# Simplified hand-offs between engines: the copies of turned tiles before the expert stage, the schedule of the first q/k projections, and the place of the last attention-sum update

A Trainium2 kernel in raw Bass, reviewed for correctness before it was run.

## The reference

~~~python
import numpy as np
import jax
import jax.numpy as jnp
def _softmax(x, axis=-1):
    return jax.nn.softmax(x, axis=axis)
def _gelu(x):
    return jax.nn.gelu(x, approximate=True)
def _silu(x):
    return jax.nn.silu(x)
def _sigmoid(x):
    return jax.nn.sigmoid(x)
def _layernorm(x, axis=-1, eps=1e-05):
    m = jnp.mean(x, axis=axis, keepdims=True)
    v = jnp.var(x, axis=axis, keepdims=True)
    return (x - m) / jnp.sqrt(v + eps)
def _scatter_add(tgt, idx, src, axis=0):
    return tgt.at[idx].add(src)
def _segment_sum(src, seg, n):
    return jax.ops.segment_sum(src, seg, n)
kernel_name = 'mk_adj_ffn_d2_adj_r2_f9a2c1'
def setup_inputs(seed: int=0):
    np.random.seed(seed)
    _w = jnp.asarray
    def _rec_inputs():
        import jax
        import jax.numpy as jnp
        _gk = jax.random.key(seed)
        x = -0.0002928 + 1 * jax.random.normal(jax.random.fold_in(_gk, 1), (1354, 256), jnp.float32)
        _a = jax.random.bernoulli(jax.random.fold_in(_gk, 2), 0.00295421, (1354, 1354))
        _a = jnp.logical_or(_a, jnp.eye(1354, dtype=bool))
        _af = _a.astype(jnp.float32)
        _af = _af * jax.random.uniform(jax.random.fold_in(_gk, 3), (1354, 1354), jnp.float32, 0.05, 1)
        adj = _af
        return (x, adj)
    x, adj = _rec_inputs()
    def _L0_gnn_setup():
        import jax, jax.numpy as jnp
        import numpy as np
        N = 4096
        DIN = 256
        DOUT = 256
        TAU = 1.0
        EPS = 1e-08
        NORM_EPS = 1e-08
        key = jax.random.key(seed)
        k1, k2, k3 = jax.random.split(key, 3)
        x = jax.random.normal(k1, (N, DIN), dtype=jnp.float32)
        adj = jax.random.uniform(k2, (N, N), dtype=jnp.float32)
        limit = float(np.sqrt(6.0 / (DIN + DOUT)))
        weight = jax.random.uniform(k3, (DIN, DOUT), dtype=jnp.float32, minval=-limit, maxval=limit)
        bias = jnp.zeros((DOUT,), dtype=jnp.float32)
        return {'x': x, 'adj': adj, 'weight': weight, 'bias': bias}
    _L0_gnn_all = _L0_gnn_setup()
    _L0_gnn_in = {k: v for k, v in _L0_gnn_all.items() if k in ('weight', 'bias')}
    del _L0_gnn_all
    def _L0_ffn_setup():
        import jax, jax.numpy as jnp
        import numpy as np
        B, S, H, E, K, DF, SH = (8, 2048, 256, 8, 2, 128, 256)
        key = jax.random.key(seed)
        ks = jax.random.split(key, 10)
        n = lambda i, shape, sc: jax.random.normal(ks[i], shape, jnp.float32) * sc
        return {'hidden_states': n(0, (B, S, H), 1.0), 'gate_w': n(1, (E, H), 0.05), 'w1': n(2, (E, H, DF), 0.05), 'b1': n(3, (E, DF), 0.01), 'w2': n(4, (E, DF, H), 0.05), 'b2': n(5, (E, H), 0.01), 'sw1': n(6, (H, SH), 0.05), 'sb1': n(7, (SH,), 0.01), 'sw2': n(8, (SH, H), 0.05), 'sb2': n(9, (H,), 0.01)}
    _L0_ffn_all = _L0_ffn_setup()
    _L0_ffn_in = {k: v for k, v in _L0_ffn_all.items() if k in ('gate_w', 'w1', 'b1', 'w2', 'b2', 'sw1', 'sb1', 'sw2', 'sb2')}
    del _L0_ffn_all
    def _L1_gnn_setup():
        import jax, jax.numpy as jnp
        import numpy as np
        N = 2048
        D_IN = 256
        D_OUT = 256
        key = jax.random.key(seed)
        k1, k2, k3 = jax.random.split(key, 3)
        X = jax.random.normal(k1, (N, D_IN), dtype=jnp.float32)
        A = jax.random.uniform(k2, (N, N), dtype=jnp.float32)
        W = jax.random.normal(k3, (D_OUT, D_IN), dtype=jnp.float32) * (1.0 / np.sqrt(D_IN))
        return {'X': X, 'A': A, 'W': W}
    _L1_gnn_all = _L1_gnn_setup()
    _L1_gnn_in = {k: v for k, v in _L1_gnn_all.items() if k in ('W',)}
    del _L1_gnn_all
    def _L1_ffn_setup():
        import jax, jax.numpy as jnp
        import numpy as np
        D, NH, HID, E = (256, 8, 1024, 8)
        EPS = 1e-05
        def _layernorm(x, g, b):
            mu = jnp.mean(x, axis=-1, keepdims=True)
            var = jnp.mean(jnp.square(x - mu), axis=-1, keepdims=True)
            return (x - mu) * jax.lax.rsqrt(var + EPS) * g + b
        key = jax.random.key(seed)
        ks = jax.random.split(key, 20)
        s = 0.02
        inp = {'x': jax.random.normal(ks[0], (4, 512, D), jnp.float32), 'Wq': jax.random.normal(ks[1], (D, D), jnp.float32) * s, 'bq': jnp.zeros((D,), jnp.float32), 'Wk': jax.random.normal(ks[2], (D, D), jnp.float32) * s, 'bk': jnp.zeros((D,), jnp.float32), 'Wv': jax.random.normal(ks[3], (D, D), jnp.float32) * s, 'bv': jnp.zeros((D,), jnp.float32), 'Wo': jax.random.normal(ks[4], (D, D), jnp.float32) * s, 'bo': jnp.zeros((D,), jnp.float32), 'g1': jnp.ones((D,), jnp.float32), 'beta1': jnp.zeros((D,), jnp.float32), 'g2': jnp.ones((D,), jnp.float32), 'beta2': jnp.zeros((D,), jnp.float32), 'Wg': jax.random.normal(ks[5], (D, E), jnp.float32) * s, 'bg': jnp.zeros((E,), jnp.float32), 'W1': jax.random.normal(ks[6], (E, D, HID), jnp.float32) * s, 'b1': jnp.zeros((E, HID), jnp.float32), 'W2': jax.random.normal(ks[7], (E, HID, D), jnp.float32) * s, 'b2': jnp.zeros((E, D), jnp.float32)}
        return inp
    _L1_ffn_all = _L1_ffn_setup()
    _L1_ffn_in = {k: v for k, v in _L1_ffn_all.items() if k in ('Wq', 'bq', 'Wk', 'bk', 'Wv', 'bv', 'Wo', 'bo', 'g1', 'beta1', 'g2', 'beta2', 'Wg', 'bg', 'W1', 'b1', 'W2', 'b2')}
    del _L1_ffn_all
    return {'x': x, 'adj': adj, 'L0_gnn_weight': _L0_gnn_in['weight'], 'L0_gnn_bias': _L0_gnn_in['bias'], 'L0_ffn_gate_w': _L0_ffn_in['gate_w'], 'L0_ffn_w1': _L0_ffn_in['w1'], 'L0_ffn_b1': _L0_ffn_in['b1'], 'L0_ffn_w2': _L0_ffn_in['w2'], 'L0_ffn_b2': _L0_ffn_in['b2'], 'L0_ffn_sw1': _L0_ffn_in['sw1'], 'L0_ffn_sb1': _L0_ffn_in['sb1'], 'L0_ffn_sw2': _L0_ffn_in['sw2'], 'L0_ffn_sb2': _L0_ffn_in['sb2'], 'L1_gnn_W': _L1_gnn_in['W'], 'L1_ffn_Wq': _L1_ffn_in['Wq'], 'L1_ffn_bq': _L1_ffn_in['bq'], 'L1_ffn_Wk': _L1_ffn_in['Wk'], 'L1_ffn_bk': _L1_ffn_in['bk'], 'L1_ffn_Wv': _L1_ffn_in['Wv'], 'L1_ffn_bv': _L1_ffn_in['bv'], 'L1_ffn_Wo': _L1_ffn_in['Wo'], 'L1_ffn_bo': _L1_ffn_in['bo'], 'L1_ffn_g1': _L1_ffn_in['g1'], 'L1_ffn_beta1': _L1_ffn_in['beta1'], 'L1_ffn_g2': _L1_ffn_in['g2'], 'L1_ffn_beta2': _L1_ffn_in['beta2'], 'L1_ffn_Wg': _L1_ffn_in['Wg'], 'L1_ffn_bg': _L1_ffn_in['bg'], 'L1_ffn_W1': _L1_ffn_in['W1'], 'L1_ffn_b1': _L1_ffn_in['b1'], 'L1_ffn_W2': _L1_ffn_in['W2'], 'L1_ffn_b2': _L1_ffn_in['b2']}
def reference(x, adj, L0_gnn_weight, L0_gnn_bias, L0_ffn_gate_w, L0_ffn_w1, L0_ffn_b1, L0_ffn_w2, L0_ffn_b2, L0_ffn_sw1, L0_ffn_sb1, L0_ffn_sw2, L0_ffn_sb2, L1_gnn_W, L1_ffn_Wq, L1_ffn_bq, L1_ffn_Wk, L1_ffn_bk, L1_ffn_Wv, L1_ffn_bv, L1_ffn_Wo, L1_ffn_bo, L1_ffn_g1, L1_ffn_beta1, L1_ffn_g2, L1_ffn_beta2, L1_ffn_Wg, L1_ffn_bg, L1_ffn_W1, L1_ffn_b1, L1_ffn_W2, L1_ffn_b2):
    import jax
    import jax.numpy as jnp
    def _L0_gnn_ref(x, adj, weight, bias):
        import jax, jax.numpy as jnp
        import numpy as np
        N = 4096
        DIN = 256
        DOUT = 256
        TAU = 1.0
        EPS = 1e-08
        NORM_EPS = 1e-08
        h = x @ weight
        norm = jnp.linalg.norm(h, axis=1, keepdims=True)
        h_norm = h / jnp.maximum(norm, NORM_EPS)
        sim = h_norm @ h_norm.T
        attn_logits = sim / TAU + jnp.log(adj + EPS)
        attn = jax.nn.softmax(attn_logits, axis=1)
        out = attn @ h + bias
        return out
    def _L0_ffn_ref(hidden_states, gate_w, w1, b1, w2, b2, sw1, sb1, sw2, sb2):
        import jax, jax.numpy as jnp
        import numpy as np
        B, S, H, E, K, DF, SH = (8, 2048, 256, 8, 2, 128, 256)
        x = hidden_states
        xf = x.reshape(-1, x.shape[-1])
        T = xf.shape[0]
        scores = jax.nn.softmax(xf @ gate_w.T, axis=-1)
        topk_w, topk_i = jax.lax.top_k(scores, K)
        topk_w = topk_w / (topk_w.sum(-1, keepdims=True) + 1e-20)
        combine = jnp.zeros((T, E), xf.dtype).at[jnp.arange(T)[:, None], topk_i].add(topk_w)
        h1 = jax.nn.relu(jnp.einsum('th,ehf->tef', xf, w1) + b1)
        eo = jnp.einsum('tef,efh->teh', h1, w2) + b2
        y = jnp.einsum('te,teh->th', combine, eo)
        shared = jax.nn.relu(xf @ sw1 + sb1) @ sw2 + sb2
        return (y + shared).reshape(x.shape)
    def _L1_gnn_ref(X, A, W):
        import jax, jax.numpy as jnp
        import numpy as np
        N = 2048
        D_IN = 256
        D_OUT = 256
        A2 = A + jnp.eye(A.shape[0], dtype=A.dtype)
        dscale = jnp.diagonal(A2) ** (-0.5)
        temp = A2 @ X @ W.T
        A_norm = dscale[:, None] * A2 * dscale[None, :]
        return jax.nn.relu(A_norm @ temp)
    def _L1_ffn_ref(x, Wq, bq, Wk, bk, Wv, bv, Wo, bo, g1, beta1, g2, beta2, Wg, bg, W1, b1, W2, b2):
        import jax, jax.numpy as jnp
        import numpy as np
        D, NH, HID, E = (256, 8, 1024, 8)
        EPS = 1e-05
        def _layernorm(x, g, b):
            mu = jnp.mean(x, axis=-1, keepdims=True)
            var = jnp.mean(jnp.square(x - mu), axis=-1, keepdims=True)
            return (x - mu) * jax.lax.rsqrt(var + EPS) * g + b
        B, S, _ = x.shape
        dh = D // NH
        q = (x @ Wq + bq).reshape(B, S, NH, dh)
        k = (x @ Wk + bk).reshape(B, S, NH, dh)
        v = (x @ Wv + bv).reshape(B, S, NH, dh)
        scores = jnp.einsum('bqhd,bkhd->bhqk', q, k) / jnp.sqrt(jnp.float32(dh)).astype(x.dtype)
        attn = jax.nn.softmax(scores, axis=-1)
        ctx = jnp.einsum('bhqk,bkhd->bqhd', attn, v).reshape(B, S, D)
        sa = ctx @ Wo + bo
        x = _layernorm(x + sa, g1, beta1)
        t = x.reshape(-1, D)
        logits = t @ Wg + bg
        idx = jnp.argmax(logits, axis=-1)
        h = jax.nn.gelu(jnp.einsum('td,edh->teh', t, W1) + b1, approximate=False)
        y = jnp.einsum('teh,ehd->ted', h, W2) + b2
        onehot = jax.nn.one_hot(idx, E, dtype=t.dtype)
        moe = jnp.einsum('ted,te->td', y, onehot).reshape(B, S, D)
        return _layernorm(x + moe, g2, beta2)
    x = x + _L0_gnn_ref(_layernorm(x, axis=-1), adj, L0_gnn_weight, L0_gnn_bias)
    x = x + _L0_ffn_ref(_layernorm(x, axis=-1)[None], L0_ffn_gate_w, L0_ffn_w1, L0_ffn_b1, L0_ffn_w2, L0_ffn_b2, L0_ffn_sw1, L0_ffn_sb1, L0_ffn_sw2, L0_ffn_sb2)[0]
    x = x + _L1_gnn_ref(_layernorm(x, axis=-1), adj, L1_gnn_W)
    x = x + _L1_ffn_ref(_layernorm(x, axis=-1)[None], L1_ffn_Wq, L1_ffn_bq, L1_ffn_Wk, L1_ffn_bk, L1_ffn_Wv, L1_ffn_bv, L1_ffn_Wo, L1_ffn_bo, L1_ffn_g1, L1_ffn_beta1, L1_ffn_g2, L1_ffn_beta2, L1_ffn_Wg, L1_ffn_bg, L1_ffn_W1, L1_ffn_b1, L1_ffn_W2, L1_ffn_b2)[0]
    return x
_drawn_inputs = setup_inputs
def setup_inputs(seed=0):
    import zlib
    import numpy as np
    out = dict(_drawn_inputs(seed))
    spreads = {'L0_gnn_bias': (0.0, 0.1),
     'L1_ffn_bq': (0.0, 0.8),
     'L1_ffn_bk': (0.0, 0.8),
     'L1_ffn_bv': (0.0, 0.8),
     'L1_ffn_bo': (0.0, 0.283),
     'L1_ffn_g1': (1.0, 0.2),
     'L1_ffn_beta1': (0.0, 0.286),
     'L1_ffn_g2': (1.0, 0.2),
     'L1_ffn_beta2': (0.0, 0.323),
     'L1_ffn_bg': (0.0, 0.344),
     'L1_ffn_b1': (0.0, 0.8),
     'L1_ffn_b2': (0.0, 0.328)}
    factors = {'L0_ffn_b1': 8.0,
     'L0_ffn_b2': 6.813,
     'L0_ffn_sb1': 7.669,
     'L0_ffn_sb2': 3.026,
     'L1_ffn_Wq': 8.0,
     'L1_ffn_Wk': 8.0,
     'L1_ffn_Wv': 5.309,
     'L1_ffn_Wo': 3.714}
    for name, (base, spread) in spreads.items():
        noise = np.random.default_rng([zlib.crc32(name.encode()), seed]).standard_normal(out[name].shape)
        drawn = base * np.exp(spread * noise) if base else spread * noise
        out[name] = jnp.asarray(drawn.astype(out[name].dtype))
    for name, factor in factors.items():
        out[name] = (out[name] * factor).astype(out[name].dtype)
    return out
~~~

## The kernel before

This version passed the check below.

Parts that the change does not touch are left out, as marked.

~~~python
import numpy as np
import concourse.bass as bass
from concourse import mybir
from contextlib import ExitStack
F32 = mybir.dt.float32
F32R = mybir.dt.float32r
BF16 = mybir.dt.bfloat16
I32 = mybir.dt.int32
U32 = mybir.dt.uint32
ALU = mybir.AluOpType
ACT = mybir.ActivationFunctionType
AX = mybir.AxisListType
P = 128
R = 1354
D = 256
H2 = D // P
T = (R + P - 1) // P
LAST = R - (T - 1) * P
NC = 3
CW = 452
RW = NC * CW
G = (T + 1) // 2
E0, F0, S0 = 8, 128, 256
HEADS, DH = 8, 32
PAIRS = HEADS // 2
KA = 3 * DH
E1, HID = 8, 1024
FC = HID // P
SLOTS = (R + E1 * (P - 1)) // P
BLOB = 2 * H2 * HID + FC + D
NORM_EPS = 1e-8
LN_EPS = 1e-5
# ... lines 33 to 38 left out
def build(nc, x, adjT, w_gnn, b_gnn, gate_wT, w1, b1T, w2, b2, sw1, sb1T, sw2, sb2, w_gnn1T,
          wq, bqT, wk, bkT, wv, bv, wo, bo, g1, beta1, g2, beta2, wg, bg, blob, out):
    ctx = ExitStack()
    with ctx:
        def sb(name, shape, dt=F32):
            return ctx.enter_context(nc.sbuf_tensor(name, shape, dt))
        def sem(name):
            return ctx.enter_context(nc.semaphore(name))
        def shared(home, name, shape):
            with nc.sbuf_tensor(name, shape, F32) as plain:
                pass
            return plain, home.enter_context(nc.sbuf_tensor(f"{name}_r", shape, F32R))
        ps = ctx.enter_context(nc.psum_tensor("ps", [P, 8, 512], F32))
# ... lines 52 to 67 left out
        with ExitStack() as first:
            hn, hn_r = shared(first, "hn", [P, T, D])
            w_gnn_s, w_gnn_lo = shared(first, "w_gnn_s", [P, H2, D])
            b_gnn_s = first.enter_context(nc.sbuf_tensor("b_gnn_s", [P, D], F32))
# ... lines 72 to 75 left out
        def sbp(name, shape, dt=F32):
            return phase.enter_context(nc.sbuf_tensor(name, shape, dt))
# ... lines 78 to 83 left out
        def sbab(name, shape, dt=F32):
            return phase_ab.enter_context(nc.sbuf_tensor(name, shape, dt))
        fT_hi = sbab("fT_hi", [P, H2, RW], F32R)
        fT_lo = sbab("fT_lo", [P, H2, RW], F32R)
        EX = E0 + S0 // F0
# ... lines 89 to 93 left out
        NE = 2
# ... lines 95 to 115 left out
        with nc.sbuf_tensor("gT", [P, H2, RW], F32) as gT:
# ... lines 117 to 124 left out
        NA = 3
# ... lines 126 to 128 left out
        NPT = 2
# ... lines 130 to 135 left out
        SW = 4
        spread = sbp("spread", [CW // SW, 2, SW])
        spread_inv = sbp("spread_inv", [CW // SW, 2, SW])
        inv_d = nc.dram_tensor("inverse_sums_scratch", [PAIRS * NC, 2, CW], F32).ap()
# ... lines 140 to 174 left out
        NW = 4
        TG = 4
        def gathered(q):
            return range(q * TG, min((q + 1) * TG, T))
        NX = 6
        wexp = sbp("wexp", [P, NW, BLOB])
        xg = sbp("xg", [P, NX, D])
        xgT = sbp("xgT", [P, 2, H2, P])
        hid = sbp("hid", [P, 2, FC, P])
        yg = sbp("yg", [P, 2, D + 2])
        moe = sbp("moe", [P, T, D + 2])
        t_d = nc.dram_tensor("moe_input_scratch", [R, D], F32).ap()
        ys_d = nc.dram_tensor("moe_output_scratch", [R + SLOTS * P, D + 2], F32).ap()
        s_x = [sem(f"x_loaded_{n}") for n in range(2)]
        s_wgnn = sem("gnn_weights_loaded")
        s_adj = [sem(f"adj_loaded_{n}") for n in range(2)]
        s_pad = sem("pads_cleared")
        s_id = sem("identity_ready")
        s_xb = sem("x_bias_added")
        ln_stats, ln_mean, ln_dev, ln_inv, ln_done = (
            sem(f"layernorm_{s}") for s in ("stats", "mean", "deviation", "inverse", "done"))
        turn_turned, turn_even, turn_odd = (sem(f"transposes_{s}") for s in ("turned", "even_copied", "odd_copied"))
        class LN:
            def __init__(self, n):
                self.n, self.tiles = n, n * T
            def wait_tile(self, eng, t):
                eng.wait_ge(ln_done, self.tiles + t + 1)
        def chunk_of(t):
            return (min((t + 1) * P, R) - 1) // CW
        def chunk_group(c):
            return (min((c + 1) * CW, R) - 1) // (2 * P)
        class Turn:
            def __init__(self, n, plain):
                self.groups, self.half = n * G, plain * G // 2
            def wait_group(self, eng, g):
                eng.wait_ge(turn_even, self.half + g // 2 + 1)
                if g:
                    eng.wait_ge(turn_odd, self.half + (g + 1) // 2)
        class Split:
            def __init__(self, n, m):
                self.groups, self.m = n * G, m
            def wait_group(self, eng, g):
                eng.wait_ge(split_lo, self.m * G + g + 1)
        split_hi, split_lo = (sem(f"transposes_{s}") for s in ("upper_part_copied", "low_part_ready"))
        ln0 = LN(0)
        tx = Split(0, 0)
        s_h = sem("h_projected")
        s_hc = sem("h_copied")
        s_ss = sem("h_squares_summed")
        s_nm = sem("h_norm_ready")
        s_rn = sem("h_norm_inverted")
        s_hn = sem("h_normalised")
        th = Split(1, 1)
# ... lines 228 to 305 left out
        s_cx = sem("head_outputs_normalised")
        s_xo = sem("attention_residual_biased")
        s_o = sem("output_projected")
        s_u = sem("attention_added")
        ln4 = LN(4)
        s_gain = sem("ln4_gain_applied")
        s_t = sem("moe_input_ready")
        s_ew = sem("moe_small_weights_loaded")
        s_c4 = sem("stage_e_constants_ready")
        s_td = sem("moe_input_stored")
        s_pl = sem("place_steps")
        s_sel = sem("selections_ready")
        s_inv = sem("slot_tokens_found")
        s_src = sem("source_rows_ready")
        s_dst = sem("target_rows_ready")
        tx4 = Turn(4, 0)
        s_lc = sem("moe_logit_chunks_ready")
        s_lt = sem("moe_logit_chunks_copied")
        s_l1 = sem("moe_logits_ready")
        s_k = sem("dispatch_steps")
        s_k2 = sem("best_expert_steps")
        s_oh = sem("choices_ready")
        s_rank = sem("ranks_ready")
        s_sl = sem("slot_experts_ready")
        s_w = [sem(f"expert_loaded_{n}") for n in range(NW)]
        s_xg = [sem(f"slot_tokens_loaded_{n}") for n in range(NX)]
        s_gt = sem("slot_tokens_turned")
        s_gc = sem("slot_tokens_copied")
        s_f1 = sem("slot_up_ready")
        s_fg = sem("slot_gelu_ready")
        s_f2 = sem("slot_down_ready")
# ... lines 337 to 346 left out
        CUT = 4
        BATCHES = ((0, CUT), (CUT, T))
        def ln_std(act, s, batches=(0, 1)):
            for n in batches:
                a, b = BATCHES[n]
                act.wait_ge(ln_mean, s.tiles + b)
                act.activation(std[:, a:b], mv[:, a:b, 1], ACT.Sqrt, bias=eps_s[:]).then_inc(ln_dev, 1)
        def preload(act, n, function):
            act.activation(warm[:, n:n + 1], eps_s[:], function)
        def ln_steps(v, s, src, dst, before=lambda t: None, arrived=lambda t: None, after=lambda t: None, ahead=CUT + 2,
                     gain=None):
            def moments(a, b):
                for t in range(a, b + 1):
# ... lines 360 to 364 left out
                    if t > a:
                        v.wait_ge(ln_stats, s.tiles + t)
                        v.bn_aggr(mv[:, t - 1, :], st[:, t - 1, :]).then_inc(ln_mean, 1)
            before(0)
            moments(0, CUT)
            moments(CUT, ahead)
            for n, (a, b) in enumerate(BATCHES):
                if gain:
                    v.wait_ge(ln_mean, s.tiles + b)
                    for t in range(a, b):
                        v.scalar_tensor_tensor(out=dst[:, t, :], in0=src[:, t, :], scalar=mv[:, t, 0:1], in1=gain[0][:],
# ... lines 376 to 379 left out
                for t in range(a, b):
                    if gain:
                        v.wait_ge(gain[2], t + 1)
                        v.scalar_tensor_tensor(out=dst[:, t, :], in0=dst[:, t, :], scalar=rstd[:, t:t + 1], in1=gain[1][:],
                                               op0=ALU.mult, op1=ALU.add).then_inc(gain[3], 1)
                    else:
                        v.tensor_scalar(dst[:, t, :], src[:, t, :], mv[:, t, 0:1], rstd[:, t:t + 1],
                                        ALU.subtract, ALU.mult).then_inc(ln_done, 1)
                    after(t)
                if n == 0:
                    moments(ahead, T)
        def turn_pe(pe, s, src, ready, banks, before=0, after=None):
            for g in range(G):
                pe.wait_ge(ready, before + min(2 * g + 2, T))
                if g >= len(banks):
                    s.wait_group(pe, g - len(banks))
                b = ps[:, banks[g % len(banks)], :].rearrange("p (k c) -> p k c", k=H2)
                for t in range(2 * g, min(2 * g + 2, T)):
                    for k in range(H2):
                        m = pe.transpose(b[:, k, (t - 2 * g) * P:(t - 2 * g) * P + rows(t)],
                                         src[0:rows(t), t, k * P:(k + 1) * P], ident[0:rows(t), 0:rows(t)])
                m.then_inc(turn_turned, 1)
                if after:
                    after(g)
        def turn_copy(eng, s, dst, banks, odd):
            for g in range(odd, G, 2):
                n = sum(rows(t) for t in range(2 * g, min(2 * g + 2, T)))
                eng.wait_ge(turn_turned, s.groups + g + 1)
                b = ps[:, banks[g % len(banks)], :].rearrange("p (k c) -> p k c", k=H2)
                o = dst[:, :, 2 * g * P:2 * g * P + n]
                if odd:
                    eng.tensor_copy(o, b[:, :, 0:n]).then_inc(turn_odd, 1)
                else:
                    eng.activation(o, b[:, :, 0:n], ACT.Copy).then_inc(turn_even, 1)
        def split_copy(eng, s, dst_hi, dst_lo, banks):
            for g in range(G):
                n = sum(rows(t) for t in range(2 * g, min(2 * g + 2, T)))
                b = ps[:, banks[g % len(banks)], :].rearrange("p (k c) -> p k c", k=H2)[:, :, 0:n]
                own = slice(2 * g * P, 2 * g * P + n)
                if dst_lo is None:
                    eng.wait_ge(turn_turned, s.groups + g + 1)
                    eng.activation(dst_hi[:, :, own], b, ACT.Copy).then_inc(split_hi, 1)
                else:
                    eng.wait_ge(split_hi, s.m * G + g + 1)
                    eng.tensor_tensor(dst_lo[:, :, own], b, dst_hi[:, :, own].bitcast(F32), ALU.subtract).then_inc(split_lo, 1)
        def product3(pe, out, a, b, start, stop, skip=False):
            for n, (p, q) in enumerate(((0, 0), (0, 1), (1, 0))):
                m = pe.matmul(out, a[p], b[q], start=start and n == 0, stop=stop and n == 2, skip_group_check=skip)
            return m
        def group(g):
            return range(2 * g, min(2 * g + 2, T))
        def gshape(ap, g):
            return ap.rearrange("p (t d) -> p t d", t=2)[0:rows(2 * g), 0:len(group(g)), :]
        def project(pe, src, wait_group, w, done, banks, freed, per=2):
            for g in range(G):
                wait_group(pe, g)
                if g >= len(banks):
                    pe.wait_ge(freed, per * (g - len(banks) + 1))
                for t in group(g):
                    for k in range(H2):
# ... lines 440 to 442 left out
        def token_product(pe, bank, t, x, w):
            for k in range(H2):
                m = product3(pe, half(bank, t)[0:rows(t), :], [f[:, k, cols(t)] for f in x], [f[:, k, :] for f in w], k == 0, k == H2 - 1)
            return m
        def half(bank, t):
            return ps[:, bank, (t % 2) * D:(t % 2 + 1) * D]
        STEPS = PAIRS * NC * T
        UNITS = PAIRS * NC
        UNIT_TILES = ((0, 4), (4, 8), (8, T))
# ... lines 452 to 460 left out
        MAX_STEPS = all_units()
        MAX_PLACE = {m: k for k, m in enumerate(m for m in MAX_STEPS if m[1] is not None)}
        FIRST = len(unit_scores(0)) + 1
        AHEAD = FIRST + 4
        RATE = 85
# ... lines 466 to 471 left out
        def route(v):
# ... lines 473 to 475 left out
            v.tensor_copy(lg[:, 0:T - 1, :], d[:, 0:T - 1, :])
            v.tensor_copy(lg[0:LAST, T - 1, :], d[0:LAST, T - 1, :]).then_inc(s_r, 1)
            v.wait_ge(s_r, 1)
            v.tensor_reduce(mx[:], lg[:], AX.X, ALU.max).then_inc(s_r, 1)
            v.wait_ge(s_r, 2)
            v.tensor_tensor(lg[:], lg[:], mx[:].unsqueeze(2).to_broadcast([P, T, E0]), ALU.subtract).then_inc(s_r, 1)
            v.wait_ge(s_er, 1)
            v.tensor_reduce(z[:], lg[:], AX.X, ALU.add).then_inc(s_r, 1)
            v.wait_ge(s_r, 4)
            v.reciprocal(z[:], z[:]).then_inc(s_r, 1)
# ... lines 486 to 490 left out
            for t in range(T):
                v.wait_ge(s_top, t + 1)
                v.max_index(topi[:, t, :], top[:, t, :], lg[:, t, :]).then_inc(s_top, 1)
            v.tensor_reduce(z[:], top[:, :, 0:2], AX.X, ALU.add).then_inc(s_r, 1)
            v.wait_ge(s_r, 7)
            v.tensor_scalar(z[:], z[:], 1e-20, None, ALU.add).then_inc(s_r, 1)
            v.wait_ge(s_r, 8)
            v.reciprocal(z[:], z[:]).then_inc(s_r, 1)
# ... lines 499 to 512 left out
            v.wait_ge(s_r, 15)
            v.tensor_tensor(cw, cw, pick[:], ALU.add).then_inc(s_comb, 1)
            v.wait_ge(s_comb, 1)
        @block.sync
        def _(sp):
# ... lines 518 to 520 left out
            sp.wait_ge(s_pad, 4)
            sp.dma_start(xt[0:LAST, T - 1, :], x[(T - 1) * P:R, :]).then_inc(s_x[1], 16)
            sp.dma_start(w_gnn_s[:], w_gnn.rearrange("(k p) o -> p k o", p=P)).then_inc(s_wgnn, 16)
            sp.dma_start(b_gnn_s[:], b_gnn.to_broadcast([P, D])).then_inc(s_wgnn, 16)
# ... lines 525 to 586 left out
            NG = len(s_ga2)
# ... lines 588 to 612 left out
        def _(pool):
# ... lines 614 to 645 left out
            SPLITS = {2: 0, 3: 1, 6: 2}
# ... lines 647 to 733 left out
        HB = (4, 5, 6, 7)
        SIMB = (6, 7)
        @block.tensor
        def _(pe):
# ... lines 738 to 759 left out
            def denominators():
                pe.wait_ge(s_es, T)
                pe.wait_ge(s_exp, NC * T)
                for i in range(T):
# ... lines 764 to 803 left out
            def down(e):
# ... lines 805 to 807 left out
                for g in range(G):
                    n = G * e + g
                    if n >= 4:
                        pe.wait_ge(s_x2, T * ((n - 4) // G) + min(2 * ((n - 4) % G) + 2, T))
                    else:
                        pe.wait_ge(s_r, 1)
# ... lines 814 to 838 left out
            m.then_inc(s_g, 1)
            def both_copied(eng, g):
                eng.wait_ge(s_ga, 1)
                eng.wait_ge(s_gv, 1)
            project(pe, gT, both_copied, w_gnn1_s, s_t1, (6, 7), s_ts)
            for j in range(T):
                pe.wait_ge(s_tl, 2 * (j + 1))
                for i in range(T):
                    m = product3(pe, half(i // 2, i)[0:rows(i), :], [a[0:rows(j), j, cols(i)] for a in (adj_hi, adj_r)],
                                 [x[0:rows(j), j, :] for x in (xn_r, ht_r)], j == 0 and i % 2 == 0, j == T - 1, True)
                    if j == T - 1 and (i % 2 or i == T - 1):
                        m.then_inc(s_p2, 1)
            def project_qk(u, c):
                w, k2 = ((wq_hi, wq_lo), (wk_hi, wk_lo))[u // 2], u % 2
                if u >= 2 and c == 0:
                    pe.wait_ge(s_lo, u - 1)
                for k in range(H2):
                    m = product3(pe, ps[:, 3 * (u % 2) + c, 0:CW], [f[:, k, k2 * P:(k2 + 1) * P] for f in w],
                                 [f[:, k, chunk(c)] for f in (xT_r, xT_lo)], k == 0, k == H2 - 1)
                if c == NC - 1:
                    m.then_inc(s_pr, 1)
            def early_projections(g):
                if g == chunk_group(0):
                    pe.wait_ge(s_was, 6)
                    pe.wait_ge(s_rl, T)
                    tx3.wait_group(pe, g)
                    project_qk(0, 0)
                    project_qk(1, 0)
            turn_pe(pe, tx3, xn, ln_done, (6, 7), ln3.tiles, early_projections)
            pe.wait_ge(s_aw, 16 * 6)
            for u, c in [(0, 1), (1, 1), (0, 2), (1, 2)] + [(u, c) for u in (2, 3) for c in range(NC)]:
                tx3.wait_group(pe, chunk_group(c))
                if c == NC - 1:
                    pe.wait_ge(s_dup, 2)
                project_qk(u, c)
            def project_v(g):
                if g == 0:
                    pe.wait_ge(s_lo, 4)
                if g >= 2:
                    pe.wait_ge(s_vc, g - 1)
                for t in group(g):
                    m = token_product(pe, 4 * (g % 2), t, (xT_r, xT_lo), (wv_hi, wv_lo))
                m.then_inc(s_vp, 1)
            def rows2(i):
                return slice(i * P, min((i + 1) * P, RW))
            def max_scores(g, h, i, part):
# ... lines 885 to 901 left out
                else:
                    pe.wait_ge(s_mx, place - 1)
                    turned = [m for m in MAX_STEPS[:k] if m[1] is None]
                    if part == 0:
                        pe.wait_ge(s_mc, len(turned))
                w = rows2(i)
                for c in ((0, 1), (2,))[part]:
# ... lines 909 to 943 left out
            for n in range(STEPS):
# ... lines 945 to 949 left out
                for item in max_items(2 * n + 1):
                    max_scores(*item)
            def heads_ready(eng, g):
                eng.wait_ge(s_cx, NC * (PAIRS - 1) + (min((2 * g + 2) * P, R) - 1) // CW + 1)
            project(pe, cT, heads_ready, wo_s, s_o, (1, 2, 3, 4, 5, 6), s_u)
            def gate(g):
                for c in range(NC):
                    if chunk_group(c) == g:
                        tx4.wait_group(pe, g)
                        for k in range(H2):
                            m = pe.matmul(ps[0:E1, 4 + c, 0:CW], wg_s[:, k, :], xT[:, k, chunk(c)], start=(k == 0), stop=(k == H2 - 1))
# ... lines 961 to 1020 left out
        def _(act):
# ... lines 1022 to 1025 left out
            for g in range(G):
                act.wait_ge(s_h, g + 1)
                bank = ps[:, HB[g % 4], :]
                act.activation(ht[0:rows(2 * g), 2 * g:2 * g + len(group(g)), :], gshape(bank, g), ACT.Copy).then_inc(s_hc, 1)
                for t in group(g):
                    if t:
# ... lines 1032 to 1037 left out
            for j in range(T):
                for c in range(NC):
                    n = NC * j + c
                    act.wait_ge(s_sim, n + 1)
                    if j >= NE and c == 0:
                        act.wait_ge(s_agg, j - NE + 1)
                    act.activation(ex[0:rows(j), j % NE, chunk(c)], ps[0:rows(j), SIMB[n % 2], 0:CW], ACT.Exp)\
                        .then_inc(s_exp, 1)
                act.wait_ge(s_e, NC * (j + 1))
                act.activation(ee_hi[0:rows(j), j % NE, :], ee[0:rows(j), j % NE, :], ACT.Copy).then_inc(s_eh, 1)
            preload(act, 1, ACT.Sqrt)
            ln_std(act, ln1)
# ... lines 1050 to 1053 left out
            for e in range(EX):
                for c in range(NC):
                    act.wait_ge(s_up, NC * e + c + 1)
                    if e >= 2 and c == 0:
                        act.wait_ge(s_dn, G * (e - 1))
                    act.activation(ee[:, e % 2, chunk(c)], ps[:, c, 0:CW], ACT.Relu, bias=b1_s[:, e:e + 1]).then_inc(s_hid, 1)
                    act.activation(ee_hi[:, e % 2, chunk(c)], ps[:, c, 0:CW], ACT.Relu, bias=b1_s[:, e:e + 1]).then_inc(s_hr, 1)
            act.wait_ge(s_init, 5)
            act.wait_ge(s_ct, 1)
            for c in range(NC):
                n = min(512, R - 512 * c)
                act.activation(combT[0:E0, 512 * c:512 * c + n], ps[0:E0, c, 0:n], ACT.Copy).then_inc(s_cc, 1)
            def upper_graph(j):
                act.activation(adj_hi[0:rows(j), j, :], adj[0:rows(j), j, :], ACT.Copy).then_inc(s_ah, 1)
            AH = 5
            preload(act, 3, ACT.Sqrt)
# ... lines 1070 to 1075 left out
            for t in range(T):
# ... lines 1077 to 1079 left out
                ln2.wait_tile(act, t)
                act.activation(ht_r[:, t, :], xn[:, t, :], ACT.Copy).then_inc(s_xh, 1)
                if t >= CUT and AH + t - CUT < T:
                    upper_graph(AH + t - CUT)
            act.wait_ge(s_g, 1)
            act.activation(gT[:, 0, :].rearrange("p (c w) -> p c w", c=NC), ps[:, 0:NC, 0:CW], ACT.Copy).then_inc(s_ga, 1)
            act.wait_ge(s_ds, 1)
            for t in range(T):
# ... lines 1088 to 1090 left out
            for t in range(T):
                act.wait_ge(s_p2, t // 2 + 1)
                act.activation(gy[0:rows(t), t, :], half(t // 2, t)[0:rows(t), :], ACT.Relu,
                               scale=dscale[0:rows(t), t:t + 1]).then_inc(s_rl, 1)
            ln_std(act, ln3)
            split_copy(act, tx3, xT_r, None, (6, 7))
# ... lines 1097 to 1100 left out
            for g in range(G):
                act.wait_ge(s_vp, g + 1)
                act.activation(va[0:rows(2 * g), 2 * g:2 * g + len(group(g)), :], gshape(ps[:, 4 * (g % 2), :], g), ACT.Copy).then_inc(s_vc, 1)
            for n in range(STEPS + 1):
                if n < STEPS:
                    act.wait_ge(s_s2, n + 1)
                    if n >= NPT:
                        act.wait_ge(s_pv, n - NPT + 1)
                    k = n % T
                    b = 1 + 2 * (n % 2)
                    act.activation(pt[0:rows(k), n % NPT, :, :], ps[0:rows(k), b:b + 2, 0:CW], ACT.Exp, scale=DH ** -0.5).then_inc(s_p, 1)
                if n and n % T == 0:
                    m = n // T - 1
                    act.wait_ge(s_pv, n)
                    if m >= 2:
                        act.wait_ge(s_cx, m - 1)
                    act.activation(acc[:, m % 2, :], ps[:, 0, 0:CW], ACT.Copy).then_inc(s_ac, 1)
            preload(act, 4, ACT.Sqrt)
            ln_std(act, ln4)
            turn_copy(act, tx4, xT, (0, 1, 2, 3), 0)
            for c in range(NC):
                act.wait_ge(s_lc, c + 1)
                act.activation(lgT[:, chunk(c)], ps[0:E1, 4 + c, 0:CW], ACT.Copy).then_inc(s_lt, 1)
            for n in range(SLOTS):
                bias = wexp[:, n % NW, 2 * H2 * HID:2 * H2 * HID + FC]
                for f in range(FC):
                    if f % (FC // 2) == 0:
                        act.wait_ge(s_f1, 2 * n + f // (FC // 2) + 1)
                        if n >= 2:
                            act.wait_ge(s_f2, n - 1)
                    act.activation(hid[:, n % 2, f, :], ps[:, 2 + 2 * (n % 2) + f // (FC // 2), f % (FC // 2) * P:(f % (FC // 2) + 1) * P],
                                   ACT.Gelu, bias=bias[:, f:f + 1]).then_inc(s_fg, 1)
            for q in range(len(s_ga2)):
                own = gathered(q)
                act.wait_ge(s_ga2[q], 32 if own.stop == T else 16)
                act.activation(std[:, own.start:own.stop], moe[:, own.start:own.stop, D + 1], ACT.Sqrt, bias=eps_s[:]).then_inc(s_sd, 1)
        @block.vector
        def _(v):
            ln_steps(v, ln0, xt, xn, arrived=lambda t: v.wait_ge(s_x[t >= CUT], 16 * (1 + (t >= CUT))))
            split_copy(v, tx, xT_r, fT_lo, (0, 1, 2, 3))
            for g in range(G):
# ... lines 1142 to 1149 left out
            for t in range(T):
                v.tensor_scalar(hn[:, t, :], ht[:, t, :], rnorm[:, t:t + 1], None, ALU.mult).then_inc(s_hn, 1)
            split_copy(v, th, fT_hi, fT_lo, (0, 1, 2, 3))
            v.wait_ge(s_hh, G)
            v.tensor_tensor(ht_r[:], ht[:], xn_r[:].bitcast(F32), ALU.subtract).then_inc(s_hl, 1)
            for j in range(T):
                if j < 3:
                    v.wait_ge(s_adj[j >= 2], 16 * (T - 2) if j >= 2 else 32)
                if j >= NE:
                    v.wait_ge(s_agg, j - NE + 1)
                    v.wait_ge(s_es, j - NE + 1)
                for c in range(NC):
                    v.wait_ge(s_exp, NC * j + c + 1)
                    v.scalar_tensor_tensor(out=ee[0:rows(j), j % NE, chunk(c)], in0=adj[0:rows(j), j, chunk(c)], scalar=NORM_EPS,
                                           in1=ex[0:rows(j), j % NE, chunk(c)], op0=ALU.add, op1=ALU.mult).then_inc(s_e, 1)
                v.wait_ge(s_eh, j + 1)
                v.tensor_tensor(ex_r[0:rows(j), j % NE, :], ee[0:rows(j), j % NE, :], ee_hi[0:rows(j), j % NE, :].bitcast(F32),
                                ALU.subtract).then_inc(s_el, 1)
            v.wait_ge(s_es, T - 1)
            v.tensor_tensor(esum[0:LAST, :], esum[0:LAST, :], ee[0:LAST, (T - 1) % NE, :], ALU.add).then_inc(s_es, 1)
            v.wait_ge(s_den, 1)
            d = ps[:, SIMB[0], 0:2 * T].rearrange("p (t a) -> p t a", a=2)
            v.reciprocal(rden[:, 0:T - 1], d[:, 0:T - 1, 0]).then_inc(s_rd, 1)
            v.reciprocal(rden[0:LAST, T - 1:T], d[0:LAST, T - 1, 0:1]).then_inc(s_rd, 1)
            v.wait_ge(s_rd, 2)
            v.wait_ge(s_xb, T)
            def add_graph(t):
                v.wait_ge(s_agg, T + t // 2)
                v.scalar_tensor_tensor(out=xt[0:rows(t), t, :], in0=half(t // 2, t)[0:rows(t), :], scalar=rden[0:rows(t), t:t + 1],
                                       in1=xt[0:rows(t), t, :], op0=ALU.mult, op1=ALU.add).then_inc(s_x1, 1)
            ln_steps(v, ln1, xt, xn, add_graph, lambda t: v.wait_ge(s_x1, t + 1))
            split_copy(v, tx1, fT_hi, fT_lo, (0, 1, 2, 3))
            route(v)
            def hidden_low(e):
                v.wait_ge(s_hr, NC * (e + 1))
                v.tensor_tensor(ex_r[:, e % 2, :], ee[:, e % 2, :], ee_hi[:, e % 2, :].bitcast(F32), ALU.subtract).then_inc(s_hd, 1)
            def add_expert(e, t):
                g = t // 2
# ... lines 1188 to 1190 left out
                v.scalar_tensor_tensor(out=xt[0:rows(t), t, :], in0=half(4 + (G * e + g) % 4, t)[0:rows(t), :],
                                       scalar=comb[0:rows(t), t, e:e + 1], in1=xt[0:rows(t), t, :],
                                       op0=ALU.mult, op1=ALU.add).then_inc(s_x2, 1)
            hidden_low(0)
            for e in range(EX):
                if e == EX // 2:
                    v.wait_ge(s_self, T)
                    for t in range(T):
                        if t:
                            v.wait_ge(s_dg, t)
                        v.tensor_tensor_reduce(sq[0:rows(t), 0:rows(t)], adj[0:rows(t), t, cols(t)], ident[0:rows(t), 0:rows(t)],
                                               1.0, 0.0, ALU.mult, ALU.add, dg[0:rows(t), t:t + 1]).then_inc(s_dg, 1)
                if e < EX - 1:
                    for t in range(T):
                        add_expert(e, t)
                    hidden_low(e + 1)
            def x2_low(t):
                if t:
                    v.wait_ge(s_xh, t)
                    v.tensor_tensor(xn_r[:, t - 1, :], xn[:, t - 1, :], ht_r[:, t - 1, :].bitcast(F32), ALU.subtract).then_inc(s_xl, 1)
            ln_steps(v, ln2, xt, xn, lambda t: add_expert(EX - 1, t), lambda t: v.wait_ge(s_x2, T * (EX - 1) + t + 1), x2_low, 7)
            x2_low(T)
            v.wait_ge(s_dgs, 1)
# ... lines 1214 to 1221 left out
            def add_second(t):
                v.wait_ge(s_rl, t + 1)
                v.tensor_tensor(xt[0:rows(t), t, :], xt[0:rows(t), t, :], gy[0:rows(t), t, :], ALU.add).then_inc(s_x3, 1)
            ln_steps(v, ln3, xt, xn, add_second, lambda t: v.wait_ge(s_x3, t + 1))
            split_copy(v, tx3, xT_r, xT_lo, (6, 7))
            v.wait_ge(split_lo, (tx3.m + 1) * G)
            for part in (xT_r, xT_lo):
                v.tensor_copy(part[:, :, R:RW], part[:, :, R - 1:R].bitcast(F32).to_broadcast([P, H2, RW - R])).then_inc(s_dup, 1)
            for u in range(4):
                v.wait_ge(s_hi, u + 1)
                c3 = lambda ap: ap.rearrange("p (c w) -> p c w", c=NC)
                v.scalar_tensor_tensor(out=c3(lo[u // 2][:, u % 2, :]), in0=ps[:, 3 * (u % 2):3 * (u % 2) + 3, 0:CW],
                                       scalar=(bq_s, bk_s)[u // 2][:, u % 2:u % 2 + 1], in1=c3(hi[u // 2][:, u % 2, :].bitcast(F32)),
                                       op0=ALU.add, op1=ALU.subtract).then_inc(s_lo, 1)
            def maxima(g, h, i, part):
                if h is None:
# ... lines 1238 to 1258 left out
                if place == last:
# ... lines 1260 to 1262 left out
                    w = (last + 1 - first) // 2
                    v.tensor_reduce(nm[:, g % 2, 0:w], mxp[:, g % 2, 0:w, 0:(2 if g else 1)], AX.X, ALU.max, negate=True).then_inc(s_neg, 1)
            for step in MAX_STEPS[0:AHEAD]:
                maxima(*step)
# ... lines 1267 to 1274 left out
                        v.wait_ge(s_sd2, 16 * m)
                    v.reciprocal(spread_inv[:], spread[:]).then_inc(s_si, 1)
            m = STEPS // T - 1
            o = (PAIRS - 1) % 2 * 2 * DH
            v.wait_ge(s_ac, m + 1)
            v.wait_ge(s_cx, m)
            v.reciprocal(rec[:], acc[2 * DH:4 * DH, m % 2, :]).then_inc(s_rc, 1)
            v.wait_ge(s_rc, 1)
            v.tensor_tensor(cT[o:o + 2 * DH, (PAIRS - 1) // 2, chunk(NC - 1)], acc[0:2 * DH, m % 2, :], rec[:], ALU.mult).then_inc(s_cx, 1)
            def add_attention(t):
                if t % 2 == 0:
                    v.wait_ge(s_o, t // 2 + 1)
                    v.wait_ge(s_xo, T)
                v.tensor_tensor(ht[0:rows(t), t, :], half(1 + t // 2, t)[0:rows(t), :], ht[0:rows(t), t, :], ALU.add).then_inc(s_u, 1)
            ln_steps(v, ln4, ht, xn, add_attention, lambda t: v.wait_ge(s_u, t + 1), gain=(g1_s, beta1_s, s_gain, s_t))
            turn_copy(v, tx4, xT, (0, 1, 2, 3), 1)
            v.wait_ge(s_l1, 1)
            v.wait_ge(s_ew, 64)
            d = ps[:, 7, 0:E1 * T].rearrange("p (t e) -> p t e", e=E1)
            v.tensor_tensor(lg[:, 0:T - 1, :], d[:, 0:T - 1, :], bg_s[:].unsqueeze(1).to_broadcast([P, T - 1, E1]), ALU.add).then_inc(s_k, 1)
            v.tensor_tensor(lg[0:LAST, T - 1, :], d[0:LAST, T - 1, :], bg_s[0:LAST, :], ALU.add).then_inc(s_k, 1)
            v.wait_ge(s_k, 2)
            for t in range(T):
                v.max(top[:, t, :], lg[:, t, :]).then_inc(s_k2, 1)
            for t in range(T):
                v.wait_ge(s_k2, t + 1)
                v.max_index(topi[:, t, :], top[:, t, :], lg[:, t, :]).then_inc(s_k2, 1)
            v.wait_ge(s_k2, 2 * T)
            v.tensor_copy(best[:], topi[:, :, 0]).then_inc(s_k, 1)
            v.wait_ge(s_k, 3)
            v.wait_ge(s_c4, 11)
# ... lines 1306 to 1313 left out
            v.wait_ge(s_k, 6)
            v.tensor_scalar(cnt[:], rank[:, T, :], float(P - 1), None, ALU.add).then_inc(s_k, 1)
            v.wait_ge(s_k, 7)
            v.tensor_scalar(cnt[:], cnt[:], 7, 7, ALU.arith_shift_right, ALU.logical_shift_left).then_inc(s_k, 1)
# ... lines 1318 to 1321 left out
            v.wait_ge(s_k, 10)
            v.tensor_reduce(base[:], prod[:], AX.X, ALU.add).then_inc(s_k, 1)
            v.wait_ge(s_k, 11)
            v.tensor_tensor(ends[:], base[:], padded[:], ALU.add).then_inc(s_k, 1)
            v.wait_ge(s_k, 12)
            v.tensor_tensor(past[:], ends[:].unsqueeze(1).to_broadcast([P, SLOTS, E1]),
                            starts[:].unsqueeze(2).to_broadcast([P, SLOTS, E1]), ALU.is_le).then_inc(s_k, 1)
            v.wait_ge(s_k, 13)
            v.tensor_reduce(slotf[:], past[:], AX.X, ALU.add).then_inc(s_k, 1)
            v.wait_ge(s_k, 14)
            v.tensor_scalar(sloti[:], slotf[:], float(E1 - 1), None, ALU.min).then_inc(s_sl, 1)
            v.tensor_tensor(rank[:, 0:T, :], rank[:, 0:T, :], base[:].unsqueeze(1).to_broadcast([P, T, E1]), ALU.add).then_inc(s_k, 1)
            v.wait_ge(s_k, 15)
            v.tensor_tensor(rank[:, 0:T, :], rank[:, 0:T, :], oh[:], ALU.mult).then_inc(s_k, 1)
            v.wait_ge(s_k, 16)
            v.tensor_reduce(pos[:], rank[:, 0:T, :], AX.X, ALU.add).then_inc(s_k, 1)
            v.wait_ge(s_k, 17)
            v.tensor_copy(posi[:], pos[:]).then_inc(s_pl, 1)
# ... lines 1340 to 1360 left out
            def slot_output(n):
# ... lines 1362 to 1364 left out
                if n >= 2:
                    v.wait_ge(s_ys[n % 2], 16 * (n // 2))
                v.tensor_tensor(y[:, 0:D], xg[:, n % NX, :], wexp[:, n % NW, BLOB - D:BLOB], ALU.add).then_inc(s_v, 1)
                v.wait_ge(s_v, 4 * n + 1)
                v.wait_ge(s_f2, n + 1)
                v.tensor_tensor(y[:, 0:D], ps[:, 6 + n % 2, 0:D], y[:, 0:D], ALU.add).then_inc(s_v, 1)
                v.wait_ge(s_v, 4 * n + 2)
                v.bn_stats(st[:, n % 2, :], y[:, 0:D]).then_inc(s_v, 1)
# ... lines 1373 to 1389 left out
            for q in range(len(s_ga2)):
# ... lines 1391 to 1393 left out
                v.wait_ge(s_is, q + 1)
                v.wait_ge(s_ga2[q], 32 if own.stop == T else 16)
                for t in own:
                    x = xt[0:rows(t), t, :]
                    v.scalar_tensor_tensor(out=x, in0=moe[0:rows(t), t, 0:D], scalar=rstd[0:rows(t), t:t + 1], in1=x,
                                           op0=ALU.mult, op1=ALU.add).then_inc(s_x4, 1)
def layout(i):
    c = np.ascontiguousarray
# ... lines 1402 to 1420 left out
def kernel(**inputs):
# ... lines 1422 to 1425 left out
    for name, a in layout({k: np.asarray(v) for k, v in inputs.items()}).items():
        arrays[f"in_{name}"] = a
        args.append(nc.dram_tensor(f"in_{name}", a.shape, mybir.dt.from_np(a.dtype), kind="ExternalInput").ap())
    args.append(nc.dram_tensor("out_x", (R, D), F32, kind="ExternalOutput").ap())
# ... lines 1430 to 1433 left out
~~~

## The change

The change puts all PSUM-to-SBUF copies of the transposed MoE input on ScalarE, counted by one semaphore `turn_copied` in place of an even/odd pair shared with VectorE. It drops the callback that started two q/k projections in the middle of the transposes and lists those two units first in the ordinary loop. It also moves the last `esum` update into the final trip of the graph-attention loop, ahead of the wait for ScalarE's rounded copy, so that the denominators can start sooner.

~~~diff
--- before.py
+++ after.py
@@ -192,9 +192,9 @@
         s_id = sem("identity_ready")
         s_xb = sem("x_bias_added")
         ln_stats, ln_mean, ln_dev, ln_inv, ln_done = (
             sem(f"layernorm_{s}") for s in ("stats", "mean", "deviation", "inverse", "done"))
-        turn_turned, turn_even, turn_odd = (sem(f"transposes_{s}") for s in ("turned", "even_copied", "odd_copied"))
+        turn_turned, turn_copied = (sem(f"transposes_{s}") for s in ("turned", "copied"))
         class LN:
             def __init__(self, n):
                 self.n, self.tiles = n, n * T
             def wait_tile(self, eng, t):
@@ -203,14 +203,12 @@
             return (min((t + 1) * P, R) - 1) // CW
         def chunk_group(c):
             return (min((c + 1) * CW, R) - 1) // (2 * P)
         class Turn:
-            def __init__(self, n, plain):
-                self.groups, self.half = n * G, plain * G // 2
+            def __init__(self, n):
+                self.groups = n * G
             def wait_group(self, eng, g):
-                eng.wait_ge(turn_even, self.half + g // 2 + 1)
-                if g:
-                    eng.wait_ge(turn_odd, self.half + (g + 1) // 2)
+                eng.wait_ge(turn_copied, g + 1)
         class Split:
             def __init__(self, n, m):
                 self.groups, self.m = n * G, m
             def wait_group(self, eng, g):
@@ -317,9 +315,9 @@
         s_sel = sem("selections_ready")
         s_inv = sem("slot_tokens_found")
         s_src = sem("source_rows_ready")
         s_dst = sem("target_rows_ready")
-        tx4 = Turn(4, 0)
+        tx4 = Turn(4)
         s_lc = sem("moe_logit_chunks_ready")
         s_lt = sem("moe_logit_chunks_copied")
         s_l1 = sem("moe_logits_ready")
         s_k = sem("dispatch_steps")
@@ -400,18 +398,14 @@
                                          src[0:rows(t), t, k * P:(k + 1) * P], ident[0:rows(t), 0:rows(t)])
                 m.then_inc(turn_turned, 1)
                 if after:
                     after(g)
-        def turn_copy(eng, s, dst, banks, odd):
-            for g in range(odd, G, 2):
-                n = sum(rows(t) for t in range(2 * g, min(2 * g + 2, T)))
-                eng.wait_ge(turn_turned, s.groups + g + 1)
+        def turn_copy(act, s, dst, banks):
+            for g in range(G):
+                n = sum(rows(t) for t in group(g))
+                act.wait_ge(turn_turned, s.groups + g + 1)
                 b = ps[:, banks[g % len(banks)], :].rearrange("p (k c) -> p k c", k=H2)
-                o = dst[:, :, 2 * g * P:2 * g * P + n]
-                if odd:
-                    eng.tensor_copy(o, b[:, :, 0:n]).then_inc(turn_odd, 1)
-                else:
-                    eng.activation(o, b[:, :, 0:n], ACT.Copy).then_inc(turn_even, 1)
+                act.activation(dst[:, :, 2 * g * P:2 * g * P + n], b[:, :, 0:n], ACT.Copy).then_inc(turn_copied, 1)
         def split_copy(eng, s, dst_hi, dst_lo, banks):
             for g in range(G):
                 n = sum(rows(t) for t in range(2 * g, min(2 * g + 2, T)))
                 b = ps[:, banks[g % len(banks)], :].rearrange("p (k c) -> p k c", k=H2)[:, :, 0:n]
@@ -856,18 +850,13 @@
                     m = product3(pe, ps[:, 3 * (u % 2) + c, 0:CW], [f[:, k, k2 * P:(k2 + 1) * P] for f in w],
                                  [f[:, k, chunk(c)] for f in (xT_r, xT_lo)], k == 0, k == H2 - 1)
                 if c == NC - 1:
                     m.then_inc(s_pr, 1)
-            def early_projections(g):
-                if g == chunk_group(0):
-                    pe.wait_ge(s_was, 6)
-                    pe.wait_ge(s_rl, T)
-                    tx3.wait_group(pe, g)
-                    project_qk(0, 0)
-                    project_qk(1, 0)
-            turn_pe(pe, tx3, xn, ln_done, (6, 7), ln3.tiles, early_projections)
+            turn_pe(pe, tx3, xn, ln_done, (6, 7), ln3.tiles)
+            pe.wait_ge(s_was, 6)
+            pe.wait_ge(s_rl, T)
             pe.wait_ge(s_aw, 16 * 6)
-            for u, c in [(0, 1), (1, 1), (0, 2), (1, 2)] + [(u, c) for u in (2, 3) for c in range(NC)]:
+            for u, c in [(0, 0), (1, 0), (0, 1), (1, 1), (0, 2), (1, 2)] + [(u, c) for u in (2, 3) for c in range(NC)]:
                 tx3.wait_group(pe, chunk_group(c))
                 if c == NC - 1:
                     pe.wait_ge(s_dup, 2)
                 project_qk(u, c)
@@ -1116,9 +1105,9 @@
                         act.wait_ge(s_cx, m - 1)
                     act.activation(acc[:, m % 2, :], ps[:, 0, 0:CW], ACT.Copy).then_inc(s_ac, 1)
             preload(act, 4, ACT.Sqrt)
             ln_std(act, ln4)
-            turn_copy(act, tx4, xT, (0, 1, 2, 3), 0)
+            turn_copy(act, tx4, xT, (0, 1, 2, 3))
             for c in range(NC):
                 act.wait_ge(s_lc, c + 1)
                 act.activation(lgT[:, chunk(c)], ps[0:E1, 4 + c, 0:CW], ACT.Copy).then_inc(s_lt, 1)
             for n in range(SLOTS):
@@ -1161,13 +1150,14 @@
                 for c in range(NC):
                     v.wait_ge(s_exp, NC * j + c + 1)
                     v.scalar_tensor_tensor(out=ee[0:rows(j), j % NE, chunk(c)], in0=adj[0:rows(j), j, chunk(c)], scalar=NORM_EPS,
                                            in1=ex[0:rows(j), j % NE, chunk(c)], op0=ALU.add, op1=ALU.mult).then_inc(s_e, 1)
+                if j == T - 1:
+                    v.wait_ge(s_es, j)
+                    v.tensor_tensor(esum[0:LAST, :], esum[0:LAST, :], ee[0:LAST, j % NE, :], ALU.add).then_inc(s_es, 1)
                 v.wait_ge(s_eh, j + 1)
                 v.tensor_tensor(ex_r[0:rows(j), j % NE, :], ee[0:rows(j), j % NE, :], ee_hi[0:rows(j), j % NE, :].bitcast(F32),
                                 ALU.subtract).then_inc(s_el, 1)
-            v.wait_ge(s_es, T - 1)
-            v.tensor_tensor(esum[0:LAST, :], esum[0:LAST, :], ee[0:LAST, (T - 1) % NE, :], ALU.add).then_inc(s_es, 1)
             v.wait_ge(s_den, 1)
             d = ps[:, SIMB[0], 0:2 * T].rearrange("p (t a) -> p t a", a=2)
             v.reciprocal(rden[:, 0:T - 1], d[:, 0:T - 1, 0]).then_inc(s_rd, 1)
             v.reciprocal(rden[0:LAST, T - 1:T], d[0:LAST, T - 1, 0:1]).then_inc(s_rd, 1)
@@ -1286,9 +1276,8 @@
                     v.wait_ge(s_o, t // 2 + 1)
                     v.wait_ge(s_xo, T)
                 v.tensor_tensor(ht[0:rows(t), t, :], half(1 + t // 2, t)[0:rows(t), :], ht[0:rows(t), t, :], ALU.add).then_inc(s_u, 1)
             ln_steps(v, ln4, ht, xn, add_attention, lambda t: v.wait_ge(s_u, t + 1), gain=(g1_s, beta1_s, s_gain, s_t))
-            turn_copy(v, tx4, xT, (0, 1, 2, 3), 1)
             v.wait_ge(s_l1, 1)
             v.wait_ge(s_ew, 64)
             d = ps[:, 7, 0:E1 * T].rearrange("p (t e) -> p t e", e=E1)
             v.tensor_tensor(lg[:, 0:T - 1, :], d[:, 0:T - 1, :], bg_s[:].unsqueeze(1).to_broadcast([P, T - 1, E1]), ALU.add).then_inc(s_k, 1)
~~~

## The check

The check is the build for the chip, then a run in the instruction-level simulator with its race detector on. The run must end, and the outputs must be finite and agree with the reference within bounds. The ways it can end:

A. it passes
B. a data race: two accesses to the same memory (SBUF, PSUM or DRAM) that nothing orders, a PSUM bank conflict among them
C. a semaphore race: a wait that different increments can meet, or an increment or clear that is not ordered with a wait and can change what the wait sees
D. deadlock or hang: instructions wait on each other for ever, whether the build finds the cycle, the simulator stops, or the run times out
E. NaN or inf turns up in an output or on the way
F. wrong values: finite, but they differ from the reference by more than the check allows
G. a read of memory that was never written or still holds another tile's data, or an access out of bounds
H. the build refuses the kernel: no space, an operand or instruction that the hardware rules do not allow, or a check of the builder such as low-precision accumulation
I. the chip stops the program with an error

## The review, before the run

Numbers used: T = 11, G = 6, NC = 3, NE = 2, LAST = 74, CUT = 4.

**1. The moved `esum` update (least trust).**
- At j = 10, VectorE writes `ee[0:74, 0, chunk(c)]` three times, each with `.then_inc(s_e, 1)`. It next executes `v.wait_ge(s_es, j)` and reads `ee[0:LAST, j % NE, :]`, which is all three chunks.
- The old order had `v.wait_ge(s_eh, j + 1)` in between. ScalarE raises `s_eh` only after `act.wait_ge(s_e, NC * (j + 1))`, so reaching 11 proved that all 33 `ee` writes had completed.
- The new order has only `s_es >= 10`. Those ten increments belong to the additions for j = 0..9, because VectorE itself supplies the eleventh. They say nothing about writes 31 to 33.
- No `v.wait_ge(s_e, NC * T)` stands before the read. The chunk 2 write is the instruction directly ahead of it, so this is a read after write on one engine with no semaphore.
- The Trainium skill's VectorE page states that the drain between VectorE instructions does not make such a pair safe, and that stale reads were measured.
- The file treats same-engine order as not given. `tensor_tensor_reduce` waits on `s_dg` just to rewrite the junk tile `sq`, `preload` uses a fresh `warm` column each time, and the `s_k` chain waits on its own previous step. A race detector that forced those waits should report this pair.
- The `esum` operand itself is ordered against the earlier additions by `s_es >= 10`.

**2. `turn_copied` and PSUM bank 4.**
- `gate(1)` handles c = 0, since `chunk_group(0)` = 451 // 256 = 1. It writes `ps[0:E1, 4, 0:CW]` after `tx4.wait_group(pe, 1)`.
- The old wait included `turn_odd >= 1`. VectorE raised it only after the whole of `ln_steps(ln4)`, hence after every `add_attention`.
- The new wait is `turn_copied >= 2`, from ScalarE, which needs the transposes of groups 0 and 1. If those wait on `s_t`, as the gain path suggests, they need `s_t >= 4`.
- After `s_t` reaches 4, VectorE still runs `moments(ahead, T)` with ahead = 6. That appears to include `add_attention(7)`, which reads `half(4, 7)`, bank 4 columns 256 to 511.
- PE writes bank 4 columns 0 to 451 on partitions 0 to 7, which overlaps that read. It may be a second race unless an omitted line waits on `s_u`.
- `gate(3)` and `gate(5)` need second-batch tiles, so VectorE is past its PSUM reads by then.

**3. `turn_copied` counts: safe.** `tx4` is the only `Turn`, and the semaphore goes from 0 to 6. `turn_pe` with four banks waits for values 1 and 2 at g = 4 and 5. ScalarE waits for `turn_turned` 25 to 30. `group` is defined before `turn_copy` is called, and the slices are the old ones.

**4. q/k projections: safe.** The units (0,0) and (1,0) now lead the list. `s_was`, `s_rl`, `s_aw` and `tx3.wait_group` all precede them. They use banks 0 and 3, while the transposes use 6 and 7. `s_pr` is still raised at c = 2, once per u.

**5. Deadlock: none found.** ScalarE's six copies depend on PE transposes, and groups 4 and 5 need copies 1 and 2. The early `esum` addition waits for additions of tiles 0..9, whose inputs are already written. `s_es` still reaches 11 for `denominators()`.

**6. Values, shapes and space.** No arithmetic, dtype or allocation changes. `xT` columns 1354 and 1355 are untouched by the copies, as before. In program order the results are the old ones, so a failure should be an ordering report. A bank 4 overlap could also change numbers, but the `esum` pair comes much earlier in the run.

Chances: A 9%, B 84%, C 2%, D 1%, E 1%, F 2%, G 0.5%, H 0.5%, I 0%.

Forecast: B

## The result

The version failed with a data race.

~~~text
RaceCondition: Single-core race (core 0)
READ(ee) without proper synchronization with prior op WRITE(ee) which is DVE instruction #108, but this READ is only synchronized with DVE instructions through #106.
Prior Instruction I-7126 : DVE TensorScalarPtr wait:S[sim_exp_ready]>=31 out=[dt.float32@ee_set:[[2712, 74], [1, 452]]] in=[dt.float32@adj_set+13560:[[14916, 74], [1, 452]], 0.00000001, dt.float32@ex_set:[[2712, 74], [1, 452]]] op0=AluOpType.add reverse0=False op1=AluOpType.mult reverse1=False apply_transpose=False is_tensor_scalar_addr=False is_scalar_tensor_tensor=True is_tensor_tensor_scan=False negate_second_output=False  update:S[edge_weights_ready]++1
Current Instruction I-7132 : DVE TensorTensor wait:S[edge_sums_added]>=10 out=[dt.float32@esum_set:[[1356, 74], [1, 1356]]] in=[dt.float32@esum_set:[[1356, 74], [1, 1356]], dt.float32@ee_set:[[2712, 74], [1, 1356]]] op=AluOpType.add  update:S[edge_sums_added]++1
~~~

## The repair

A later version passed the same check. Against the failing version:

~~~diff
--- before.py
+++ after.py
@@ -1146,18 +1146,19 @@
                     v.wait_ge(s_adj[j >= 2], 16 * (T - 2) if j >= 2 else 32)
                 if j >= NE:
                     v.wait_ge(s_agg, j - NE + 1)
                     v.wait_ge(s_es, j - NE + 1)
                 for c in range(NC):
                     v.wait_ge(s_exp, NC * j + c + 1)
                     v.scalar_tensor_tensor(out=ee[0:rows(j), j % NE, chunk(c)], in0=adj[0:rows(j), j, chunk(c)], scalar=NORM_EPS,
                                            in1=ex[0:rows(j), j % NE, chunk(c)], op0=ALU.add, op1=ALU.mult).then_inc(s_e, 1)
                 if j == T - 1:
+                    v.wait_ge(s_e, NC * T)
                     v.wait_ge(s_es, j)
                     v.tensor_tensor(esum[0:LAST, :], esum[0:LAST, :], ee[0:LAST, j % NE, :], ALU.add).then_inc(s_es, 1)
                 v.wait_ge(s_eh, j + 1)
                 v.tensor_tensor(ex_r[0:rows(j), j % NE, :], ee[0:rows(j), j % NE, :], ee_hi[0:rows(j), j % NE, :].bitcast(F32),
                                 ALU.subtract).then_inc(s_el, 1)
             v.wait_ge(s_den, 1)
             d = ps[:, SIMB[0], 0:2 * T].rearrange("p (t a) -> p t a", a=2)
             v.reciprocal(rden[:, 0:T - 1], d[:, 0:T - 1, 0]).then_inc(s_rd, 1)
             v.reciprocal(rden[0:LAST, T - 1:T], d[0:LAST, T - 1, 0:1]).then_inc(s_rd, 1)
~~~

## Why

**The fault.** The change moves the last `esum` addition into trip j = 10 of the graph-attention loop (T = 11, NE = 2, NC = 3, LAST = 74). It now stands directly after the three `ee` writes of that trip:

- The three writes go to `ee[0:rows(j), j % NE, chunk(c)]`, slot 0, each with `.then_inc(s_e, 1)`. They take `s_e` from 30 to 33.
- Then come `v.wait_ge(s_es, j)` and the addition that reads `ee[0:LAST, j % NE, :]`, all 1356 columns of slot 0.

The only semaphore wait between the last of these writes and the read is `s_es >= 10`; the `s_exp` waits between the writes reach back no further than `s_e` 30, for which ScalarE waits at the end of trip 9. Those ten increments count the additions for tiles 0 to 9, because VectorE itself makes the eleventh. None of them depends on writes 31 to 33. Both sides are VectorE instructions, but the check does not accept program order on VectorE as ordering for this read after a write.

**How the message arises.**
- The prior instruction waits for `S[sim_exp_ready]>=31`. From `v.wait_ge(s_exp, NC * j + c + 1)`, 31 is j = 10, c = 0. Its output is 74 partitions by 452 columns at the start of `ee`, which is chunk 0 of slot 0.
- The current instruction waits for `S[edge_sums_added]>=10` and reads 74 by 1356 from the same place.
- The tool says the read is synchronized "through #106", while the write is #108. A trip before the last holds four VectorE instructions. If the tool numbers them in code order, #107 is the `ex_r` subtraction of trip 9 and #106 its last `ee` write. That fits an ordering which ends with the additions up to tile 9, or with ScalarE's wait for `s_e` 30 by way of `s_exp`. The tool does not print this mapping, so it is an inference.
- Chunk 0 is the pair reported. By the code, chunks 1 and 2 lack ordering in the same way.

**Why the old order passed.** The addition stood after the loop, behind `v.wait_ge(s_eh, j + 1)` for j = 10. ScalarE raises `s_eh` only after `act.wait_ge(s_e, NC * (j + 1))`, so `s_eh >= 11` implied `s_e >= 33`. The dependence on the `ee` writes went through ScalarE, and the move stepped out in front of it.

**The repair.** One line is added: `v.wait_ge(s_e, NC * T)`. In the lines printed, `s_e` is raised only by the 33 `ee` writes, so 33 means that all three chunks of trip 10 are complete. This is a true ordering and cures the fault. It also keeps the addition ahead of the wait for ScalarE's copy, so the intended earlier start remains.

**The rest of the change.** The repair leaves `turn_copied`, `turn_copy` and the q/k projection order untouched, and that version passed. They are not the cause. The overlap suspected on PSUM bank 4 was not reported there. In the lines printed, `ln_std(act, ln4)` stands ahead of `turn_copy` and waits on `ln_mean` for all 11 tiles, which orders that pair.

## On a chip

Whether it does harm on a chip is not shown: the Trainium skill's VectorE page reports, as measured on trn2, stale reads of the tail of a tile that the previous VectorE instruction had just written when no semaphore lay between. Here chunk 2 is the write directly ahead of the addition, but the measured copy read the tail alone, while the addition starts at column 0 and comes to chunk 2 after 904 columns; if tail columns were stale, they would put tile 8's edge weights, the earlier content of slot 0, into the softmax denominators. The same page says one intervening VectorE instruction removed the effect, so the reported chunk 0, with two in between, is less exposed; this kernel was not run on a chip.

## The review in hindsight

The review was right in letter and place. The deciding step was to ask what the remaining wait proves: "Those ten increments belong to the additions for j = 0..9". It paired this with what the old order had gained from `s_eh >= 11` by way of ScalarE's wait on `s_e`. It also named the absent `v.wait_ge(s_e, NC * T)`, which is the line that the repair adds.

It stressed chunk 2 as the instruction directly ahead, while the tool reported chunk 0. It had listed all of "writes 31 to 33", so the reported pair was covered.

Its second suspicion, the overlap on PSUM bank 4, was left conditional on an omitted line. The repaired version keeps `turn_copied` and passed, so the run did not bear it out.

## What to carry to other kernels

When an instruction moves ahead of a wait, write down everything that the wait proved, including what it proved through another engine, and find a new wait or an explicit drain for each item that the moved instruction needs. Here a wait on ScalarE's copy also proved that VectorE's own writes had completed. Consecutive instructions on VectorE do not order a read after a write, for this race detector or, by the skill's VectorE page, on trn2. A wait on a semaphore says nothing of a write that the instructions which raised it neither made, waited for nor followed on their engine, so count whose increments reach the value.
